# A change to a kernel

A Trainium2 kernel in raw Bass. Each change is traced through the code before it is run; then its result is given, and at the end why.

## The inputs

From the reference program:

~~~python
kernel_name = 'mk_flamingo_gated_d2_seqx_r8_79eb75'
~~~

The reference program's inputs, by name, type and shape:

~~~text
x: float32 [16, 128, 256]
ctx_2048: float32 [16, 128, 256]
g_xattn: float32 [2]
g_ffn: float32 [2]
L0_xattn_ssm_kernel: float32 [16, 256]
L0_xattn_D: float32 [16]
L0_ffn_w12: float32 [8, 256, 256]
L0_ffn_w3: float32 [8, 256, 128]
L0_ffn_router_w: float32 [8, 256]
L0_ffn_expert_bias: float32 [8]
L0_ffn_sw1: float32 [1024, 256]
L0_ffn_sw2: float32 [1024, 256]
L0_ffn_sw3: float32 [256, 1024]
L1_ffn_Wr: float32 [32, 256]
L1_ffn_br: float32 [32]
L1_ffn_W1: float32 [32, 128, 256]
L1_ffn_W2: float32 [32, 256, 128]
L1_ffn_Ws1: float32 [256, 256]
L1_ffn_Ws2: float32 [256, 256]
~~~

## The kernel

This version passes the check below. Parts that the changes do not touch are left out, as marked.

~~~python
from contextlib import ExitStack
import concourse.bass as bass
from concourse import mybir
F32 = mybir.dt.float32
F32R = mybir.dt.float32r
BF16 = mybir.dt.bfloat16
ALU = mybir.AluOpType
ACT = mybir.ActivationFunctionType
AX_X = mybir.AxisListType.X
P = 128
NB = 16
D = 256
T = NB * P
# ... lines 14 to 21 left out
BLK = 512
NBLK = T // BLK
BPB = BLK // P
# ... lines 25 to 27 left out
S = 4
# ... lines 29 to 38 left out
def build(nc, x, ctx_rev, ctx_rev_t, ctx_nat, ctx_nat_t, g_x, g_f, kpad, d_skip, wu0, rw0, eb0, wu1, rw1, br1,
          ident_c, anti_c, identb_c, rowmask_c, headmask_c, causal_c, out):
    top = ExitStack()
    with top:
# ... lines 43 to 49 left out
        X = sb("X", [P, NB, D])
# ... lines 51 to 75 left out
        def part_of(phase, part):
            first = BPB if phase == "a" else 2 * BPB
            return slice(first, NB) if part else slice(0, first)
        def variances(dve, phase, part):
            moments_made, ready, _ = deviation_sems[phase]
            bs = part_of(phase, part)
            for b in range(NB)[bs]:
# ... lines 83 to 85 left out
            dve.tensor_scalar(vpe[:, bs], mv[:, bs, 1], EPS, None, ALU.add).then_inc(ready, 1)
        def deviations(pool, phase, part):
            _, ready, done = deviation_sems[phase]
            bs = part_of(phase, part)
            pool.wait_ge(ready, part + 1)
            pool.tensor_tensor(rstd[:, bs], vpe[:, bs], mhalf[:, bs], ALU.pow).then_inc(done, 1)
        pa = ExitStack()
        with pa:
# ... lines 94 to 140 left out
            with nc.Block() as block:
                @block.sync
                def _(sp):
                    def keys(start, u):
                        rows = ctx_rev[start, :].rearrange("(s r) d -> r s d", r=32)
                        for term in range(4):
                            sp.dma_start(KR[32 * term:32 * term + 32, u, :, :], rows).then_inc(s_kr[u], 16)
                    keys(slice(0, P), 0)
                    xv = x.rearrange("(b p) d -> p b d", p=P)
                    def rows(i):
                        sp.dma_start(X[:, 4 * i:4 * i + 4, :], xv[:, 4 * i:4 * i + 4, :]).then_inc(s_x[i], 16)
                    def kernel_table(v):
                        src = bass.AP(kpad.tensor, kpad.offset + v * 384, [[1, P], [4 * 384, 4], [1, D]])
                        sp.dma_start(TM[:, v, :, 0:D], src).then_inc(s_ks[v], 16)
                    def values(i):
                        ht = slice(T // 2 * i, T // 2 * (i + 1))
                        sp.dma_start(cRT[:, :, ht], ctx_rev_t.rearrange("(c p) t -> p c t", p=P)[:, :, ht]).then_inc(s_cx[i], 16)
# ... lines 158 to 164 left out
                    keys(slice(P, 2 * P), 1)
# ... lines 166 to 168 left out
                    for tag, rw, rbias in (("f0", rw0, eb0), ("f1", rw1, br1)):
                        sp.dma_start(router[tag][0][:], rw.rearrange("(c p) e -> p c e", p=P)).then_inc(s_rl, 16)
                        sp.dma_start(router[tag][1][:], rbias.partition_broadcast(P)).then_inc(s_rl, 16)
                    with sp.Fori(1, NB // 2) as i:
                        for u in range(2):
                            sp.wait_ge(s_k4, i * 2 + (u + 1))
# ... lines 175 to 286 left out
                def _(pe):
# ... lines 288 to 314 left out
                    def values(b, u, t):
# ... lines 316 to 319 left out
                        for blk in range(2):
                            for g in range(4):
                                slot = 2 * t + g // 2
                                cols = slice(0, D) if blk == 0 else slice(P, D)
                                wc = slice(0, D) if blk == 0 else slice(D, 384)
# ... lines 325 to 348 left out
                def _(dve):
                    dve.sem_inc(s_w, 4)
                    dve.sem_inc(s_xd, 2)
                    def query(b, u):
                        dve.wait_ge(s_qs, 2 * b + 2)
                        xb = X[:, bass.ds(b, 1), :].rearrange("p a d -> p (a d)")
# ... lines 355 to 364 left out
                    def residual(b, u):
                        dve.wait_ge(s_a2, 4 * b + 12)
                        xb = X[:, bass.ds(b, 1), :].rearrange("p a d -> p (a d)")
                        dve.scalar_tensor_tensor(xb, acc_bank, tg[:, 0:1], xb, ALU.mult, ALU.add).then_inc(s_xd, 1)
                    def moments(b):
                        dve.wait_ge(s_xd, b + 3)
                        plain(dve)
                        xb = X[:, bass.ds(b, 1), :].rearrange("p a d -> p (a d)")
# ... lines 373 to 383 left out
                    def input_moments(i):
                        dve.wait_ge(s_x[i], 16)
                        for b in range(4 * i, 4 * i + 4):
                            st.up(dve.bn_stats(stats[:, b, :], X[:, b, :]))
# ... lines 388 to 419 left out
                            batch(i * 2 + u, u, True, True)
                    dve.wait_ge(s_sd, 2 * BPB)
                    variances(dve, "f0", 0)
                    batch(NB - 2, 0, True, True)
                    batch(NB - 1, 1, True, False)
                    residual(NB - 1, 1)
                    moments(NB - 1)
        def feed_forward(tag, E, U, gated, wu, gates, tgcol, route, final):
            WC = 768 if gated else 512
            HB = 2 if gated else 4
            LA = 1 if gated else 2
            WA = 2
            YL = 0 if gated else 1
            YC = 0 if gated else S
            NU = NBLK * U
            pf = ExitStack()
            with pf:
                xh = sb(f"xh{tag}", [P, 2, T], F32R, pf)
                xl = sb(f"xl{tag}", [P, 2, T], F32R, pf)
                xn = sb(f"xn{tag}", [P, 2, BPB, D], F32, pf)
                rwf, bias = router[tag]
                rwh = sb(f"rwh{tag}", [P, 2, E], F32R, pf)
                rwl = sb(f"rwl{tag}", [P, 2, E], F32R, pf)
                lts = sb(f"lts{tag}", [E, BLK], F32, pf)
                lg = sb(f"lg{tag}", [P, BPB, E], F32, pf)
                gt = sb(f"gt{tag}", [P, BPB, E], F32, pf)
                gts = sb(f"gts{tag}", [E, BLK], F32, pf)
                ones = sb(f"ones{tag}", [U - E, BLK], F32, pf)
                s_r = deviation_sems[tag][2]
                s_rw = sem(f"{tag}_router_split")
                s_n = sem(f"{tag}_normed")
                s_l = sem(f"{tag}_lo_ready")
                s_t = sem(f"{tag}_transposed")
                s_h = sem(f"{tag}_hi_ready")
                s_lt = sem(f"{tag}_logits_t")
                s_lc = sem(f"{tag}_logits_t_copied")
                s_lg = sem(f"{tag}_logits")
                s_lgc = sem(f"{tag}_logits_copied")
                s_sg = sem(f"{tag}_sigmoid")
                s_gt = sem(f"{tag}_gates_ready")
                s_gT = sem(f"{tag}_gates_t")
                s_gc = sem(f"{tag}_gates_t_copied")
                s_gst = sem(f"{tag}_gates_stored")
                s_ro = sem(f"{tag}_route_step")
                s_on = sem(f"{tag}_ones_set")
                s_os1 = sem(f"{tag}_ones_stored")
                rt = route(pf, lg, gt, bias, s_ro)
                wraw = sb(f"wraw{tag}", [P, S, WC], F32, pf)
                whi = sb(f"whi{tag}", [P, S, WC], F32R, pf)
                wlo = sb(f"wlo{tag}", [P, S, WC], F32R, pf)
                G = sb(f"G{tag}", [P, S, BLK], F32, pf)
                r = sb(f"r{tag}", [P, S, BLK], F32, pf)
                t = sb(f"t{tag}", [P, S, BLK], F32, pf)
                y = sb(f"y{tag}", [P, S, BLK], F32, pf)
                yhi = sb(f"yhi{tag}", [P, S, BLK], F32R, pf)
                ylo = sb(f"ylo{tag}", [P, S, BLK], F32R, pf)
                os_ = sb(f"os{tag}", [P, 2, BLK], F32, pf)
                s_wl = [sem(f"{tag}_w_loaded{i}") for i in range(S)]
                s_gl = [sem(f"{tag}_g_loaded{i}") for i in range(S)]
                s_wh = sem(f"{tag}_w_hi")
                s_wo = sem(f"{tag}_w_lo")
                s_hd = sem(f"{tag}_hidden")
                s_ac = sem(f"{tag}_activated")
                s_td = sem(f"{tag}_t_done")
                s_re = sem(f"{tag}_rectified")
                s_yd = sem(f"{tag}_y_done")
                s_yh = sem(f"{tag}_y_hi")
                s_yl = sem(f"{tag}_y_lo")
                s_od = sem(f"{tag}_unit_out")
                s_os = sem(f"{tag}_out_scaled")
                s_ot = sem(f"{tag}_out_t")
                s_xa = sem(f"{tag}_x_added")
                s_xs = sem(f"{tag}_x_step")
                s_fin = sem(f"{tag}_stored")
                def acc(blk):
                    return bank[2 + blk % 2]
                NS = U - E
                TAIL = (U // S - 1) * S
                def head(blk):
                    return S if gated and blk > 0 else 2 * S
# ... lines 500 to 508 stand in the diff
                    return pair[:, 0, :], pair[:, 1, :]
                def gates_bank(m):
                    return bank[2 if m == 3 else 3][0:E, 0, :]
                with nc.Block() as block:
                    def slot_value(blk, n, loop):
                        if loop is None:
                            return 16 * ((blk * U + n) // S + 1)
                        i, u = loop
                        return i * 16 + 16 * ((blk * U + u) // S + 1)
                    def walk(eng, unit, between=None):
                        for blk in range(NBLK):
                            base = blk * U
                            for n in range(head(blk)):
                                unit(blk, base + n, n, (base + n) % S, slot_value(blk, n, None))
                                if between:
                                    between(blk, n)
                            if TAIL - head(blk) == S:
                                for n in range(head(blk), TAIL):
                                    unit(blk, base + n, n, (base + n) % S, slot_value(blk, n, None))
                            else:
                                with eng.Fori(head(blk) // S, TAIL // S) as i:
                                    for u in range(S):
                                        unit(blk, i * S + (base + u), i * S + u, (base + u) % S, slot_value(blk, None, (i, u)))
                            for n in range(TAIL, U):
                                unit(blk, base + n, n, (base + n) % S, slot_value(blk, n, None))
                                if between:
                                    between(blk, n)
                    def is_int(v):
# ... lines 537 to 542 stand in the diff
                            sp.dma_start(wraw[:, slot, :], src).then_inc(s_wl[slot], 16)
                        def store_gates(m):
# ... lines 545 to 553 stand in the diff
                            sp.wait_ge(s_yd, N + 1)
                            cols = slice(blk * BLK, (blk + 1) * BLK)
                            row = gates[n:n + 1, cols] if is_int(n) else gates[bass.ds(n, 1), cols]
                            sp.dma_start(G[:, slot, :], row.rearrange("a t -> (a t)").partition_broadcast(P)).then_inc(s_gl[slot], 16)
                        def between(blk, n):
                            if n == (TAIL if blk == 0 else S - 1) and blk < NBLK - 1:
                                store_gates(blk + 1)
                        weights(0, 0, 0)
                        sp.wait_ge(s_on, 1)
                        sp.dma_start(gates[0:NS, :].rearrange("s (b t) -> s b t", b=NBLK),
                                     ones[:].unsqueeze(1).broadcast_to((NS, NBLK, BLK))).then_inc(s_os1, 16)
                        for N in range(1, S):
                            weights(N, N, N)
                        sp.wait_ge(s_os1, 16)
# ... lines 568 to 577 stand in the diff
                        pool.memset(ones[:], 1.0).then_inc(s_on, 1)
                        deviations(pool, tag, 1)
                        def mult(blk, N, n, slot, landed):
                            pool.wait_ge(s_ac, N + 1)
                            pool.wait_ge(s_gl[slot], landed)
                            pool.wait_ge(s_yl, N + 1)
                            pool.tensor_tensor(y[:, slot, :], t[:, slot, :], G[:, slot, :], ALU.mult).then_inc(s_yd, 1)
                        def w_lo(blk, N, n, slot, landed):
                            pool.wait_ge(s_wh, N + 1)
                            pool.tensor_tensor(wlo[:, slot, :], wraw[:, slot, :], whi[:, slot, :].bitcast(F32),
                                               ALU.subtract).then_inc(s_wo, 1)
                        walk(pool, w_lo if gated else mult)
                        if not final:
                            deviations(pool, "c", 0)
                    @block.scalar
                    def _(act):
                        def w_hi(N, slot, landed):
                            act.wait_ge(s_wl[slot], landed)
                            act.wait_ge(s_od, N + 1)
                            act.activation(whi[:, slot, :], wraw[:, slot, :], ACT.Copy).then_inc(s_wh, 1)
                        def y_hi(N, slot):
                            act.wait_ge(s_yd, N + S + 1)
                            act.wait_ge(s_od, N + 1)
                            act.activation(yhi[:, slot, :], y[:, slot, :], ACT.Copy).then_inc(s_yh, 1)
                        def hidden(N, slot, hb):
                            act.wait_ge(s_hd, N + 1)
                            act.wait_ge(s_yd, N + 1)
                            if gated:
                                act.activation(r[:, slot, :], bank[hb][:, 0, :], ACT.Silu).then_inc(s_ac, 1)
                            else:
                                act.activation(r[:, slot, :], bk(hb), ACT.Relu).then_inc(s_re, 1)
                        def square(N, slot):
                            act.wait_ge(s_re, N + 1)
                            act.activation(t[:, slot, :], r[:, slot, :], ACT.Square).then_inc(s_ac, 1)
                        def unit(blk, N, n, slot, landed):
                            def weights():
                                if not (is_int(N) and N + WA >= NU):
                                    w_hi(N + WA, (slot + WA) % S, landed + 16 * ((slot + WA) // S))
                            hidden(N, slot, slot % HB)
                            if gated:
                                weights()
                            if YL == 0:
                                y_hi(N, slot)
                            elif not (is_int(N) and N == 0):
                                y_hi(N - 1, (slot - 1) % S)
                            if not gated:
                                square(N, slot)
                                weights()
                        def epilogue(blk):
                            if YL == 1 and blk == NBLK - 1:
                                y_hi(NU - 1, (NU - 1) % S)
                            act.wait_ge(s_od, S + (blk + 1) * U)
                            if blk > 0:
                                act.wait_ge(s_ot, blk)
                            for c in range(2):
                                last = act.activation(os_[:, c, :], acc(blk)[:, c, :], ACT.Copy, scale=tg[:, tgcol:tgcol + 1])
                            last.then_inc(s_os, 1)
                        def x_hi(m):
                            act.wait_ge(s_t, m + 1)
                            for c in range(2):
                                last = act.activation(xh[:, c, m * BLK:(m + 1) * BLK], prep_banks(m)[c], ACT.Copy)
                            last.then_inc(s_h, 1)
                        def logits_t_copy(m):
                            act.wait_ge(s_lt, m + 1)
                            if m > 0:
                                act.wait_ge(s_lg, m)
                            act.activation(lts[:], prep_banks(m)[0][0:E, :], ACT.Copy).then_inc(s_lc, 1)
                        def sigmoid(m):
                            act.wait_ge(s_lgc, m + 1)
                            if m > 0:
                                act.wait_ge(s_gt, m)
                            act.activation(rt.sc[:], lg[:], ACT.Sigmoid).then_inc(s_sg, 1)
                        def gates_t_copy(m):
                            act.wait_ge(s_gT, m + 1)
                            if m > 0:
                                act.wait_ge(s_gst, 16 * m)
                            act.activation(gts[:], gates_bank(m), ACT.Copy).then_inc(s_gc, 1)
                        def between(blk, n):
                            if n == 1 and blk > 0:
                                epilogue(blk - 1)
                            if n == GT0 + 1 and blk == 0:
# ... lines 659 to 662 left out
                            if blk + 2 < NBLK:
# ... lines 664 to 669 left out
                            if n == 0 and 0 < blk < NBLK - 1:
# ... lines 671 to 681 left out
                        epilogue(NBLK - 1)
                    @block.vector
                    def _(dve):
                        dve.sem_inc(s_yd if gated else s_wo, S)
                        dve.sem_inc(s_td if gated else s_yl, S)
                        dve.sem_inc(s_xa, 4)
# ... lines 688 to 695 left out
                        def unit(blk, N, n, slot, landed):
                            if gated:
# ... lines 698 to 705 left out
                            elif not (is_int(N) and N == 0):
                                y_lo(N - 1, (slot - 1) % S)
                            if not gated and not (is_int(N) and N + WA >= NU):
                                w_lo(N + WA, (slot + WA) % S)
                        def residual(blk, i):
                            dve.wait_ge(s_ot, blk + 1)
                            xv = X[:, blk * BPB + 2 * i:blk * BPB + 2 * i + 2, :].rearrange("p b d -> p (b d)")
                            dve.tensor_tensor(xv, acc(blk)[:, i, :], xv, ALU.add).then_inc(s_xa, 1)
                            if i == 1 and not final:
                                dve.wait_ge(s_xa, 2 * blk + 6)
                                for b in range(blk * BPB, (blk + 1) * BPB):
                                    dve.bn_stats(stats[:, b, :], X[:, b, :]).then_inc(s_xs, 1)
                        def normed(m, half):
# ... lines 719 to 721 left out
                            for j in (2 * half, 2 * half + 1):
                                b = m * BPB + j
                                last = dve.tensor_scalar(xn[:, m % 2, j, :], X[:, b, :], mv[:, b, 0:1], rstd[:, b:b + 1],
                                                         ALU.subtract, ALU.mult)
                            last.then_inc(s_n, 1)
                        def x_lo(m, c):
                            dve.wait_ge(s_h, m + 1)
                            tok = slice(m * BLK, (m + 1) * BLK)
# ... lines 730 to 743 left out
                        making = {m: gates_of(m) for m in range(NBLK)}
# ... lines 745 to 750 left out
                        def between(blk, n):
                            if blk == 0:
                                route_parts(0, ROUTE0, n)
                                route_parts(1, ROUTE1, n)
# ... lines 755 to 760 left out
                            if blk + 2 < NBLK:
# ... lines 762 to 769 left out
                        for half in range(2):
                            normed(0, half)
# ... lines 772 to 777 left out
                        for half in range(2):
                            normed(1, half)
                        for c in range(2):
                            x_lo(1, c)
                        for N in range(0 if gated else WA):
# ... lines 783 to 788 left out
                        for i in range(2):
                            residual(NBLK - 1, i)
                    @block.tensor
                    def _(pe):
                        pe.sem_inc(s_od, S)
                        def h_prod(blk, N, slot):
                            pe.wait_ge(s_wo, S + N + 1)
                            if gated:
                                pe.wait_ge(s_td, N + S - HB + 1)
                            else:
                                pe.wait_ge(s_re, N - HB + 1) if not (is_int(N) and N < HB) else None
                            xs = slice(blk * BLK, (blk + 1) * BLK)
                            for a in range(2 if gated else 1):
                                o = bank[slot % HB][:, a, :] if gated else bk(slot % HB)
                                m = 0
                                for c in range(2):
                                    wc = slice(a * D + c * P, a * D + (c + 1) * P)
# ... lines 806 to 809 left out
                        def o_prod(blk, N, n, slot):
                            pe.wait_ge(s_yl, N + 1 + YC)
                            first = is_int(n) and n == 0
                            end = is_int(n) and n == U - 1
                            if first:
                                pe.wait_ge(s_xa, 2 * blk + 2)
                                if blk == 0:
                                    pe.wait_ge(s_lgc, 1)
                                else:
                                    pe.wait_ge(s_gc, min(blk + 2, NBLK))
                            for c in range(2):
                                wc = slice(WC - D + c * P, WC - D + (c + 1) * P)
# ... lines 822 to 825 left out
                        def unit(blk, N, n, slot, landed):
                            if not (is_int(N) and N + LA >= NU):
                                nxt = blk + 1 if is_int(n) and n + LA >= U else blk
# ... lines 829 to 837 left out
                        def transposed(m):
# ... lines 839 to 842 left out
                            if m == 3:
                                pe.wait_ge(s_xa, 6)
# ... lines 845 to 848 left out
                        def logits_t(m):
# ... lines 850 to 852 left out
                            tok = slice(m * BLK, (m + 1) * BLK)
# ... lines 854 to 876 left out
                        def between(blk, n):
                            if n == 1 and blk > 0:
                                epilogue(blk - 1)
                            if blk + 2 < NBLK:
# ... lines 881 to 888 left out
                            if blk == 0 and n == GT0:
# ... lines 890 to 905 left out
                        epilogue(NBLK - 1)
# ... lines 907 to 1000 left out
        with pc:
# ... lines 1002 to 1048 left out
            with nc.Block() as block:
                @block.sync
                def _(sp):
                    sp.dma_start(headmask[:], headmask_c).then_inc(s_hm, 16)
                    for i, (first, end) in enumerate(((0, 2), (2, NB // 2), (NB // 2, NB))):
                        ht = slice(first * P, end * P)
                        sp.dma_start(KT[:, :, ht], ctx_nat_t.rearrange("(c p) t -> p c t", p=P)[:, :, ht]).then_inc(s_cl[i], 16)
                        if i == 0:
                            sp.dma_start(causal[:], causal_c).then_inc(s_cc, 16)
                            sp.dma_start(identb[:], identb_c).then_inc(s_cc, 16)
                    with sp.Fori(0, NB // 2) as i:
                        for u in range(2):
                            sp.wait_ge(s_pv, 8 * i + (4 * u + 4))
                            sp.dma_start(V[:, u, 0:D], ctx_nat[bass.ds(i * 2 * P + u * P, P), :]).then_inc(s_vl[u], 16)
# ... lines 1063 to 1182 left out
                def _(dve):
# ... lines 1184 to 1186 left out
                    def normed(b, u):
                        dve.wait_ge(s_xt, b + 1)
                        xb = X[:, bass.ds(b, 1), :].rearrange("p a d -> p (a d)")
# ... lines 1190 to 1212 left out
                    def residual(b, u):
                        dve.wait_ge(s_sd, 3 * b + 2)
                        xb = X[:, bass.ds(b, 1), :].rearrange("p a d -> p (a d)")
                        dve.scalar_tensor_tensor(xb, ov[:], tg[:, 1:2], xb, ALU.mult, ALU.add).then_inc(s_xd, 1)
                    def moments(b):
                        xb = X[:, bass.ds(b, 1), :].rearrange("p a d -> p (a d)")
# ... lines 1219 to 1301 left out
~~~

## The check

Each version is built for the chip and then run in the instruction-level simulator with its race detector on. The run must end, and the outputs must be finite and agree with the reference within bounds. A version can fail by a data race, a semaphore race, a deadlock, NaN or inf, wrong values, a read of memory that it has not written, or a refusal by the build. The simulator fills memory that was never written with NaN and refuses most reads of bytes that still belong to an earlier tile.

## Change 1, to the kernel above

~~~diff
--- before.py
+++ after.py
@@ -500,9 +500,9 @@
                 TRA, SPLIT, LOG = (2, (3, 3), TAIL) if gated else (3, (4, 5), 5)
                 ADD = (2, 2) if gated else (2, 3)
                 ROUTE0 = (0,) if gated else (0, 0, 0, 1, 1, 1)
-                ROUTE1 = (2,) if gated else (2, 2, 3, 3, 4, 4)
+                ROUTE1 = (2,) if gated else (3, 3, 4, 4, 5, 5)
                 ROUTE = (TAIL + 3,) if gated else tuple(TAIL + i for i in range(ROUTE_PARTS))
-                GT0 = 1 if gated else 0
+                GT0 = 1
                 GT1 = S if gated else S + 2
                 def prep_banks(m):
                     pair = bank[(2, 3, 3, 2)[m]]
@@ -537,6 +537,7 @@
                         return isinstance(v, int)
                     @block.sync
                     def _(sp):
+                        EARLY = S if gated else S + 2
                         def weights(N, n, slot):
                             sp.wait_ge(s_wo, N + 1)
                             src = wu[n] if is_int(n) else wu[bass.ds(n, 1), :, :].rearrange("a p c -> (a p) c")
@@ -545,9 +546,11 @@
                             sp.wait_ge(s_gc, m + 1)
                             sp.dma_start(gates[NS:U, m * BLK:(m + 1) * BLK], gts[:]).then_inc(s_gst, 16)
                         def unit(blk, N, n, slot, landed):
-                            if not (blk == 0 and is_int(n) and n < S):
+                            if not (blk == 0 and is_int(n) and n < EARLY):
                                 weights(N, n, slot)
                             if is_int(n) and blk == 0 and n == min(NS, S + 1):
+                                for e in range(S, EARLY):
+                                    weights(e, e, e % S)
                                 store_gates(0)
                             if is_int(n) and n == (NS if blk == 0 else 0):
                                 sp.wait_ge(s_gst, 16 * (blk + 1))
@@ -568,10 +571,11 @@
                         walk(sp, unit, between)
                         if final:
                             for blk in range(NBLK):
-                                sp.wait_ge(s_xa, 2 * blk + 6)
-                                sp.dma_start(out.rearrange("(b p) d -> p b d", p=P)[:, blk * BPB:(blk + 1) * BPB, :],
-                                             X[:, blk * BPB:(blk + 1) * BPB, :]).then_inc(s_fin, 16)
-                            sp.wait_ge(s_fin, 16 * NBLK)
+                                for half in range(2):
+                                    sp.wait_ge(s_xa, 2 * blk + half + 5)
+                                    bs = slice(blk * BPB + 2 * half, blk * BPB + 2 * half + 2)
+                                    sp.dma_start(out.rearrange("(b p) d -> p b d", p=P)[:, bs, :], X[:, bs, :]).then_inc(s_fin, 16)
+                            sp.wait_ge(s_fin, 2 * 16 * NBLK)
                     @block.gpsimd
                     def _(pool):
                         pool.sem_inc(s_wo if gated else s_yd, S)
~~~

### Trace

1. The hunks, in order.
 - H1: `ROUTE1` for the ungated call goes from (2,2,3,3,4,4) to (3,3,4,4,5,5). `GT0` goes from 0 to 1 for ungated and stays 1 for gated. This moves gate transpose 0 (PE), its copy (ACT) and route parts of block 1 (DVE).
 - H2: a new name `EARLY` on sync, 4 gated and 6 ungated.
 - H3: `unit` on sync skips `weights` for n < EARLY in block 0. At n == min(NS, 5) it issues weights S..EARLY-1 before `store_gates(0)`. Touches `wraw`, `s_wl`, `s_wo`.
 - H4: the final store is split in halves; `s_xa` thresholds, `X` slices and the `s_fin` total change.

2. Gated call. `range(S, EARLY)` is `range(4, 4)`, which is empty, and `n < EARLY` is the old `n < S`. `GT0` and `ROUTE1` keep their values. Only the final store could differ there.

3. Is every weight loaded exactly once in the ungated call? Weights 0..3 go before `walk`, and 4 and 5 go in the hook. In block 0 `head` is 2*S = 8, so n = 4 and 5 are Python integers and the skip applies to exactly those two. From n = 6 the old call runs. In later blocks `blk == 0` is false, so all load. The slots are `e % S` = 0 and 1, the same as `(base + n) % S`.

4. Is `wraw` overwritten too early? `weights(4)` waits `s_wo` >= 5. DVE seeds `s_wo` with 4 and adds one per ungated `w_lo`, so 5 means w_lo(0) is done and 6 means w_lo(1) is done. The loop `for N in range(0 if gated else WA)` is a two-trip DVE prologue, which fits w_lo(0) and w_lo(1) preceding the walk; its body is left out. `unit` then issues `w_lo(N + WA, ...)`, so unit 0 makes w_lo(2). The count is unchanged from the old place of the call, so the slot protection is the same expression with the same N. The second load on `s_wl[0]` follows consumption of the first, so two loads never share a semaphore in flight there. The `s_wo` waits of the hook's two weight loads cannot be held by anything later than the prologue.

5. Does the later gate copy deadlock against sync? ACT copies the gates in `between` at n == GT0 + 1 = 2, after ACT unit 2. That unit runs hidden(2), y_hi(1), square(2), then w_hi(4). w_hi(4) waits for the second load in slot 0, `s_wl[0]` >= 32. Sync's `store_gates(0)` waits `s_gc` >= 1, which comes after that. If the hook sits at n = 2 and weights(4) stayed at n = 4, this would be a cycle. The new lines issue weights(4) before `store_gates(0)`, so that edge is removed.

6. A second edge: y_hi(1) waits `s_yd` >= 1 + 4 + 1 = 6, so mult(0) and mult(1) must be done, and mult(1) needs G row 1 in `s_gl[1]`. Sync loads G row 1 in unit 1. If NS were 1, the hook and its store would stand in unit 1 before that load, and ACT and sync would block each other. NS = U - E is not printed as a number.
 - The ungated `ROUTE` is `TAIL + i for i in range(ROUTE_PARTS)`, and both other route tuples have six entries. For `TAIL + 5` to be a unit of the block, U - TAIL >= 6. As TAIL = (U//4 - 1)*4, U - TAIL = 4 + U%4, so U%4 is 2 or 3. With an expert count that is a multiple of four, NS is 2 or 3 modulo 4, not 1. The value of `ROUTE_PARTS` itself is not shown, so this is strong but not complete.

7. Run with NS = 2. Sync unit 0 loads G0, unit 1 loads G1 (`s_yd` seeded 4 by Pool). Unit 2 issues weights 4 and 5 and waits for `s_gc`. ACT unit 1 does y_hi(0) after mult(0); ACT unit 2 does y_hi(1) after mult(1), then square(2). w_hi(4) also needs `s_od` >= 5, seeded 4, so o_prod(0) must finish. That needs `s_yl` >= 0 + 1 + 4, meaning y_lo(0), which DVE unit 1 makes after y_hi(0). This closes without the gate copy.

8. PE side: the transpose of gates 0 now follows PE unit 1, whose o_prod(1) needs y_lo(1) from DVE unit 2, which needs y_hi(1), ahead of w_hi(4) on ACT. Looking ahead, h_prod(3) needs `s_wo` >= 8, so w_lo(3), in DVE unit 1, fed by w_hi(3) in ACT unit 1. DVE finishes ROUTE0 at n = 1, before unit 2. So PE reaches the transpose, ACT copies after unit 2, `s_gc` becomes 1 and sync proceeds. For NS = 3 the hook only moves later, after G2. For NS >= 5 it stands at n = 5; G4 needs only `s_yd` >= 5, mult(0), so sync still reaches weights(4).

9. Route of block 1. DVE parts start at n = 3, one later, as does the chain behind PE `GT0`. PE's transpose 0 at n = 1 depends on DVE unit 2, so a DVE part at n = 3 can wait for it without a cycle; parts left at 2 would be tighter. They end at n = 5; GT1 = S + 2 = 6 is still after. Preparation of block 2 uses TRA 3, SPLIT (4, 5), LOG 5; in DVE `between` the `route_parts(1, ...)` call precedes the `blk + 2 < NBLK` branch, so route part 5 is issued before block 2 work at n = 5. `sigmoid(2)` waits `s_gt` >= 2, so `rt.sc` is protected by that line.
 - Where DVE copies the logits of block 1 is left out. Whether a position fixed at n = 1 would block behind PE's transpose, no printed line shows.

10. PSUM. `gates_bank(0)` is bank[3] and acc(0) is bank[2]; acc(1) in bank[3] starts only after `pe.wait_ge(s_gc, min(blk + 2, NBLK))`, which is 3 for block 1. The one-unit delay stays far inside that. `transposed(2)` goes to bank[3] at n = 3, still after transpose 0 on PE's queue; its own waits are left out.

11. Final store. `s_xa` is seeded 4 and each `residual(blk, i)` adds 1, so after half 0 it is 2*blk + 5 and after half 1 it is 2*blk + 6. For block 0 the waits are 5 and 6, for block 3 they are 11 and 12; the last value is 4 + 8 = 12. `residual` half i writes X blocks blk*4 + 2i and the next, exactly `bs`. Eight DMAs add 16 each: 2*16*4 = 128, the awaited value. The Trainium skill's DMA engines page says only the full count shows that the data landed, and the full total is what is awaited. Both sides are [128, 2, 256].

12. Weighing. No certain fault appears in the printed lines. The riskiest place is the wait cycle between ACT's w_hi(4) and sync's `store_gates(0)`; `weights(e, e, e % S)` placed ahead of the store closes it for NS of 2 or more. What remains is a hang if NS is 1 or an unseen DVE step is pinned to the old unit. The forecast is a pass, with deadlock as the likeliest alternative.

Verdict before the run: it passes the check (chance of passing: 77 in 100).

### Result

The version passed the check.

## Why change 1 passed

A near version deadlocked:

~~~text
DeadlockException: Deadlock detected!
simulate(): machine quiescent with 17 timeline(s) still parked — deadlock:
  core 0 I-6112: parked on SemWait { wait: SyncWait { sync_type: semaphore, id: 227, ant_name: Some("f1_gates_t_copied"), wait_mode: sem_ge_imm, wait_value: Some(1), wait_reg: None }, receive_overhead_ns: 0 }
  core 0 I-6662: parked on SemWait { wait: SyncWait { sync_type: semaphore, id: 238, ant_name: Some("f1_g_loaded2"), wait_mode: sem_ge_imm, wait_value: Some(16), wait_reg: None }, receive_overhead_ns: 8 }
[cut]
~~~

From that version to this one:

~~~diff
--- before.py
+++ after.py
@@ -538,4 +538,5 @@
                     @block.sync
                     def _(sp):
+                        EARLY = S if gated else S + 2
                         def weights(N, n, slot):
                             sp.wait_ge(s_wo, N + 1)
@@ -546,7 +547,9 @@
                             sp.dma_start(gates[NS:U, m * BLK:(m + 1) * BLK], gts[:]).then_inc(s_gst, 16)
                         def unit(blk, N, n, slot, landed):
-                            if not (blk == 0 and is_int(n) and n < S):
+                            if not (blk == 0 and is_int(n) and n < EARLY):
                                 weights(N, n, slot)
                             if is_int(n) and blk == 0 and n == min(NS, S + 1):
+                                for e in range(S, EARLY):
+                                    weights(e, e, e % S)
                                 store_gates(0)
                             if is_int(n) and n == (NS if blk == 0 else 0):
@@ -569,8 +572,9 @@
                         if final:
                             for blk in range(NBLK):
-                                sp.wait_ge(s_xa, 2 * blk + 6)
-                                sp.dma_start(out.rearrange("(b p) d -> p b d", p=P)[:, blk * BPB:(blk + 1) * BPB, :],
-                                             X[:, blk * BPB:(blk + 1) * BPB, :]).then_inc(s_fin, 16)
-                            sp.wait_ge(s_fin, 16 * NBLK)
+                                for half in range(2):
+                                    sp.wait_ge(s_xa, 2 * blk + half + 5)
+                                    bs = slice(blk * BPB + 2 * half, blk * BPB + 2 * half + 2)
+                                    sp.dma_start(out.rearrange("(b p) d -> p b d", p=P)[:, bs, :], X[:, bs, :]).then_inc(s_fin, 16)
+                            sp.wait_ge(s_fin, 2 * 16 * NBLK)
                     @block.gpsimd
                     def _(pool):
~~~

The version holds because sync issues the weight load ACT needs before it waits for ACT's gate copy. With `GT0 = 1` in the ungated call, ACT copies the gates at n == 2, after its unit 2. That unit ends in `w_hi(4)`, which waits `s_wl[0]` >= 32, the second load into slot 0.

The near version keeps `n < S`, so that load stands in sync's unit 4, behind `store_gates(0)`, which waits `s_gc` >= 1. The message shows one end of this and one queue held by it. One instruction is parked on `f1_gates_t_copied` >= 1, which is sync's store. Another is parked on `f1_g_loaded2` >= 16, which is Pool's `mult` for unit 2. Pool has passed slot 1 but G2 is not loaded, so sync stands at n = 2 and `min(NS, S + 1)` gives NS = 2. ACT's own park at `w_hi(4)` is cut from the message; it is likely from the code.

Here `weights(e, e, e % S)` for e = 4 and 5 precedes `store_gates(0)`. Its waits, `s_wo` >= 5 and 6, need only w_lo(0) and w_lo(1), so the cycle opens. The skip `n < EARLY` keeps each load single. The rule comes from the code: a queue must not wait for a result whose producer needs a load issued later on that queue. The split store is independent of this.

On a chip. No chip run of this version is shown, and a pass in the simulator leaves that open.

The trace in hindsight. The forecast was right. Step 5 decided it: it derived the cycle between `w_hi(4)` and `store_gates(0)` and the line that removes it; step 7 ran the actual case, NS = 2. Step 6 rested on a guessed six-part `ROUTE`; the near run's message now gives NS = 2, which settles the NS = 1 doubt. Steps 4, 9 and 10 leaned on left-out lines (the DVE prologue, the block 1 logits copy, the waits of `transposed`); the pass settles for this simulator that none of them blocks or races. The final-store counts recompute: `s_xa` reaches 4 + 8 = 12 and `s_fin` 8 * 16 = 128.

To carry over. When a step that another queue waits on is moved one unit later, list every wait its engine must pass first, and check that the waiting queue has already issued the loads those waits need.
